# GNN kernel: adjacency-tile construction rebuilt from bf16 three-part quads to single fp32 one-hot matmuls, with its tables, iotas and semaphores

A Trainium2 kernel in raw Bass, reviewed for correctness before it was run.

## The reference

~~~python
import numpy as np
import jax
import jax.numpy as jnp
def _softmax(x, axis=-1):
    return jax.nn.softmax(x, axis=axis)
def _gelu(x):
    return jax.nn.gelu(x, approximate=True)
def _silu(x):
    return jax.nn.silu(x)
def _sigmoid(x):
    return jax.nn.sigmoid(x)
def _layernorm(x, axis=-1, eps=1e-05):
    m = jnp.mean(x, axis=axis, keepdims=True)
    v = jnp.var(x, axis=axis, keepdims=True)
    return (x - m) / jnp.sqrt(v + eps)
def _scatter_add(tgt, idx, src, axis=0):
    return tgt.at[idx].add(src)
def _segment_sum(src, seg, n):
    return jax.ops.segment_sum(src, seg, n)
kernel_name = 'mk_gnn_preln_d2_gnn_r8_89a80f'
def setup_inputs(seed: int=0):
    np.random.seed(seed)
    _w = jnp.asarray
    def _rec_inputs():
        import jax
        import jax.numpy as jnp
        _gk = jax.random.key(seed)
        x = -0.0005121 + 1.001 * jax.random.normal(jax.random.fold_in(_gk, 1), (6250, 64), jnp.float32)
        _s = jax.random.randint(jax.random.fold_in(_gk, 2), (100000,), 0, 6250, jnp.int32)
        _d = jax.random.randint(jax.random.fold_in(_gk, 3), (100000,), 0, 6250, jnp.int32)
        _loop = jnp.arange(6250, dtype=jnp.int32)
        src = jnp.concatenate([_s, _d, _loop])
        dst = jnp.concatenate([_d, _s, _loop])
        _o = jnp.argsort(dst, stable=True)
        src = src[_o]
        dst = dst[_o]
        edge_attr_64 = 0.000189758 + 1.00013 * jax.random.normal(jax.random.fold_in(_gk, 11), (206250, 64), jnp.float32)
        edge_weight = jax.random.uniform(jax.random.fold_in(_gk, 13), (206250,), jnp.float32, 0.0, 0.999998)
        return (x, src, dst, edge_attr_64, edge_weight)
    x, src, dst, edge_attr_64, edge_weight = _rec_inputs()
    def _L0_gnn_setup():
        import jax, jax.numpy as jnp
        import numpy as np
        N, E = (6250, 100000)
        NODE_D, EDGE_D, HID = (64, 64, 64)
        key = jax.random.key(seed)
        ks = jax.random.split(key, 12)
        node_features = jax.random.normal(ks[0], (N, NODE_D), dtype=jnp.float32)
        edge_index = jax.random.randint(ks[1], (2, E), 0, N, dtype=jnp.int64)
        edge_features = jax.random.normal(ks[2], (E, EDGE_D), dtype=jnp.float32)
        s = 0.05
        W1 = jax.random.normal(ks[3], (NODE_D + EDGE_D, HID), dtype=jnp.float32) * s
        b1 = jax.random.normal(ks[4], (HID,), dtype=jnp.float32) * s
        W2 = jax.random.normal(ks[5], (HID, HID), dtype=jnp.float32) * s
        b2 = jax.random.normal(ks[6], (HID,), dtype=jnp.float32) * s
        U1 = jax.random.normal(ks[7], (NODE_D + HID, HID), dtype=jnp.float32) * s
        c1 = jax.random.normal(ks[8], (HID,), dtype=jnp.float32) * s
        U2 = jax.random.normal(ks[9], (HID, NODE_D), dtype=jnp.float32) * s
        c2 = jax.random.normal(ks[10], (NODE_D,), dtype=jnp.float32) * s
        return {'node_features': node_features, 'edge_index': edge_index, 'edge_features': edge_features, 'W1': W1, 'b1': b1, 'W2': W2, 'b2': b2, 'U1': U1, 'c1': c1, 'U2': U2, 'c2': c2}
    _L0_gnn_all = _L0_gnn_setup()
    _L0_gnn_in = {k: v for k, v in _L0_gnn_all.items() if k in ('W1', 'b1', 'W2', 'b2', 'U1', 'c1', 'U2', 'c2')}
    del _L0_gnn_all
    def _L1_gnn_setup():
        import jax, jax.numpy as jnp
        import numpy as np
        N_NODES = 6250
        N_EDGES = 100000
        D_FEAT = 64
        key = jax.random.key(seed)
        k1, k2, k3 = jax.random.split(key, 3)
        x = jax.random.normal(k1, (N_NODES, D_FEAT), dtype=jnp.float32)
        eidx = jax.random.randint(k2, (2, N_EDGES), 0, N_NODES, dtype=jnp.int64)
        enorm = jax.random.uniform(k3, (N_EDGES,), dtype=jnp.float32)
        return {'x': x, 'eidx': eidx, 'enorm': enorm}
    _L1_gnn_all = _L1_gnn_setup()
    _L1_gnn_in = {k: v for k, v in _L1_gnn_all.items() if k in ()}
    del _L1_gnn_all
    return {'x': x, 'src': src, 'dst': dst, 'edge_attr_64': edge_attr_64, 'edge_weight': edge_weight, 'L0_gnn_W1': _L0_gnn_in['W1'], 'L0_gnn_b1': _L0_gnn_in['b1'], 'L0_gnn_W2': _L0_gnn_in['W2'], 'L0_gnn_b2': _L0_gnn_in['b2'], 'L0_gnn_U1': _L0_gnn_in['U1'], 'L0_gnn_c1': _L0_gnn_in['c1'], 'L0_gnn_U2': _L0_gnn_in['U2'], 'L0_gnn_c2': _L0_gnn_in['c2']}
def reference(x, src, dst, edge_attr_64, edge_weight, L0_gnn_W1, L0_gnn_b1, L0_gnn_W2, L0_gnn_b2, L0_gnn_U1, L0_gnn_c1, L0_gnn_U2, L0_gnn_c2):
    import jax
    import jax.numpy as jnp
    def _L0_gnn_ref(node_features, edge_index, edge_features, W1, b1, W2, b2, U1, c1, U2, c2):
        import jax, jax.numpy as jnp
        import numpy as np
        N, E = (6250, 100000)
        NODE_D, EDGE_D, HID = (64, 64, 64)
        src = edge_index[0]
        dst = edge_index[1]
        src_features = node_features[src]
        msg_input = jnp.concatenate([src_features, edge_features], axis=-1)
        h = jax.nn.relu(msg_input @ W1 + b1)
        messages = h @ W2 + b2
        aggregated = jax.ops.segment_sum(messages, dst, num_segments=node_features.shape[0])
        update_input = jnp.concatenate([node_features, aggregated], axis=-1)
        g = jax.nn.relu(update_input @ U1 + c1)
        new_node_features = g @ U2 + c2
        return new_node_features
    def _L1_gnn_ref(x, eidx, enorm):
        import jax, jax.numpy as jnp
        import numpy as np
        N_NODES = 6250
        N_EDGES = 100000
        D_FEAT = 64
        sidx, tidx = (eidx[0], eidx[1])
        message = x[sidx] * enorm[:, None]
        res = jax.ops.segment_sum(message, tidx, num_segments=x.shape[0])
        return res
    edge_index = jnp.stack([src, dst])
    h = jnp.maximum(_layernorm(x, axis=-1), 0.0)
    x = x + _L0_gnn_ref(h, edge_index, edge_attr_64, L0_gnn_W1, L0_gnn_b1, L0_gnn_W2, L0_gnn_b2, L0_gnn_U1, L0_gnn_c1, L0_gnn_U2, L0_gnn_c2)
    h = jnp.maximum(_layernorm(x, axis=-1), 0.0)
    x = x + _L1_gnn_ref(h, edge_index, edge_weight)
    return x
_drawn_inputs = setup_inputs
def setup_inputs(seed=0):
    import zlib
    import numpy as np
    out = dict(_drawn_inputs(seed))
    spreads = {}
    factors = {'edge_attr_64': 3.034, 'L0_gnn_c1': 4.032, 'L0_gnn_b1': 2.75}
    for name, (base, spread) in spreads.items():
        noise = np.random.default_rng([zlib.crc32(name.encode()), seed]).standard_normal(out[name].shape)
        drawn = base * np.exp(spread * noise) if base else spread * noise
        out[name] = jnp.asarray(drawn.astype(out[name].dtype))
    for name, factor in factors.items():
        out[name] = (out[name] * factor).astype(out[name].dtype)
    return out
~~~

## The kernel before

This version passed the check below.

Parts that the change does not touch are left out, as marked.

~~~python
from contextlib import ExitStack
import concourse.bass as bass
from concourse import mybir
ALU = mybir.AluOpType
ACT = mybir.ActivationFunctionType
F32 = mybir.dt.float32
I32 = mybir.dt.int32
BF16 = mybir.dt.bfloat16
F16 = mybir.dt.float16
AX_X = mybir.AxisListType.X
ds = bass.ds
P = 128
D = 64
T = 8
GE = P * T
W = 40
RING = 3
TWO = 2
NP = 125
BLK = 5
CN = NP * BLK
BC = BLK * D
WT = 6
PARTS = 3
FAR = -20000.0
ROUND = 12582912.0
SLACK = 31.0
STAGE = 4
SPLIT = 3
PIECES = 10
SLOTS = 4
ALONE = 6
def steps(eng, count, unroll, body):
    assert count % unroll == 0
    for slot in range(unroll):
        body(slot, slot)
    with eng.Fori(1, count // unroll) as turn:
        for slot in range(unroll):
            body(turn * unroll + slot, slot)
def piped(eng, count, unroll, stages, between=None, alone=None):
    assert count % unroll == 0
    longest = max(lag for lag, _ in stages)
    alone = alone or -(-max(longest, 1) // unroll) * unroll
# ... lines 44 to 54 left out
    for c in range(count, count + longest):
        step(c, c % unroll)
def unrolled(count, stages, at, between):
    for c in range(count + max(lag for lag, _ in stages)):
        if c == at:
# ... lines 60 to 84 left out
def build(nc, x, src, dst, edge_attr, edge_weight, w1, b1, w2, b2, u1, c1, u2, c2, out):
    N = x.shape[0]
    E = src.shape[0]
    NB = N // NP
    CHUNKS = NB // BLK
    FULL = E // GE
    GROUPS = FULL + 1
    OVERLAP = FULL * GE - (E - GE)
    HALF = (GROUPS // 2 + 1, GROUPS // 2 - 1)
    BATCHES = GROUPS // 2
    TILES = GROUPS * T
    COLS = 2 * T * WT
    GC = T * WT
    ROW = NB * GC
    KEYS = NB * WT
    PARAMETERS = 9
    WINDOWS = -(-N // W)
# ... lines 102 to 104 left out
    SUMMED = [min(GROUPS, -int(-(CN * (c + 1) + SLACK) // per_group) + 1) for c in range(CHUNKS)]
    READY = [SUMMED[c] + 6 for c in range(CHUNKS)]
# ... lines 107 to 114 left out
    FIRST_PIECE = [sum(len(pieces(i)) for i in range(b)) for b in range(BATCHES + 1)]
    LAST_BATCH = [(SUMMED[c] - 1) // 2 for c in range(CHUNKS)]
    table1 = nc.dram_tensor("table1", (N, D), F32, kind="Internal").ap()
    table2 = nc.dram_tensor("table2", (N, D), F32, kind="Internal").ap()
    adjacency = [nc.dram_tensor(f"adjacency{h}", (HALF[h], P, ROW), F32, kind="Internal").ap() for h in range(2)]
    partial = nc.dram_tensor("partial", (BATCHES, P, COLS), F32, kind="Internal").ap()
    with ExitStack() as ctx:
        def sb(name, shape, dt=F32):
            return ctx.enter_context(nc.sbuf_tensor(name, shape, dt))
        def psum(name, shape):
            return ctx.enter_context(nc.psum_tensor(name, shape, F32))
        def sem(name):
            return ctx.enter_context(nc.semaphore(name))
# ... lines 128 to 141 left out
        t_stage = sb("t_stage", [D + 1, 2, CN])
        stage = sb("stage", [P, max(STAGE * ROW, 10 * GE)])
        tiles = stage[:, 0:STAGE * ROW].rearrange("p (s h c) -> p s h c", s=STAGE, h=NB)
        early = stage[:, 0:10 * GE].rearrange("g (k h e) -> g k h e", k=5, h=2)
        wgt_g = early[:, 0]
# ... lines 147 to 151 left out
        key_g = early[:, 4]
        piece = stage[:, 0:PIECES * 4 * BLK * GC].rearrange("p (s w) -> p s w", s=PIECES)
        t_base = sb("t_base", [P, 2, T])
        t_max = sb("t_max", [P, 2, T])
# ... lines 156 to 158 left out
        t_bad = sb("t_bad", [P, 2, T])
        base = sb("base", [P, 2])
        least = sb("least", [P, 2])
        bad = sb("bad", [P, 2 * T + 2])
        bad_all = sb("bad_all", [P, 1])
        fast_f = sb("fast_f", [P, 1])
        fast_i = sb("fast_i", [P, 1], I32)
        base_row = sb("base_row", [1, GROUPS], I32)
        t_cols = sb("t_cols", [P, 2, P])
        col_off = sb("col_off", [P, 2, GC])
        node_off = sb("node_off", [P, BATCHES])
        idx = sb("idx", [P, GROUPS, T], I32)
        rel = sb("rel", [P, GROUPS, T])
        key = sb("key", [P, GROUPS, T], F16)
        lo = sb("lo", [P, GROUPS, T], F16)
        part = [sb(f"part{k}", [P, GROUPS, T], BF16) for k in range(PARTS)]
        rings = sb("rings", [P, 3 * TWO * T * D + TWO * T * (D + 1)])
        eaT = rings[:, 0:TWO * T * D].rearrange("p (s a e) -> p s a e", s=TWO, e=P)
        pre = rings[:, TWO * T * D:2 * TWO * T * D].rearrange("p (s t f) -> p s t f", s=TWO, f=D)
        lo_g = rings[:, 0:2 * GE].rearrange("g (h e) -> g h e", h=2)
        ea_ring = rings[:, 2 * TWO * T * D:3 * TWO * T * D].rearrange("p (s f) -> p s f", s=TWO)
        hid = rings[:, 3 * TWO * T * D:].rearrange("p (s t f) -> p s t f", s=TWO, f=D + 1)
        rows = sb("rows", [P, RING, T, D])
        hot = sb("hot", [P, TWO, T, W])
        h_stage = hot[0:NP, :, :, :].rearrange("p s t w -> p (s t w)").rearrange("p (s f) -> p s f", s=2)
        key_now = sb("key_now", [P, T])
        QW = 2 * P
        KW = 2 * KEYS
        bld = sb("bld", [P, 2 * (QW + PARTS * QW + KW)])
        bld_bf = bld[:, :].bitcast(BF16)
        assert 2 * GROUPS * T <= 2 * (QW + PARTS * QW + KW) and PIECES * 4 * BLK * GC <= STAGE * ROW
        def quad(at, n):
            return bld_bf[:, 2 * at:2 * at + 4 * n].rearrange("p (e t) -> p e t", t=4)
        hot_eq = [quad(s * QW, P) for s in range(2)]
        hot_w = [[quad(2 * QW + s * (PARTS * QW + KW) + k * QW, P) for k in range(PARTS)] for s in range(2)]
        hot_key = [bld_bf[:, 2 * at:2 * at + 4 * KEYS].rearrange("p (t c) -> p t c", t=4)
                   for at in (2 * QW + PARTS * QW, 2 * QW + 2 * PARTS * QW + KW)]
        wgt = bld[:, 0:GROUPS * T].rearrange("p (g t) -> p g t", t=T)
        w_left = bld[:, GROUPS * T:2 * GROUPS * T].rearrange("p (g t) -> p g t", t=T)
        s_back = bld[:, 0:SLOTS * COLS].rearrange("p (s c) -> p s c", s=SLOTS)
        u_side = bld[:, 512:512 + 2 * P].rearrange("p (s c) -> p s c", s=2)
        u_turn = bld[:, 768:768 + 2 * D].rearrange("p (s f) -> p s f", s=2)
        place_hot = bld[:, 896:896 + 4 * W].rearrange("p (s c) -> p s c", s=2)
        iota_key = sb("iota_key", [P, KEYS], F16)
        iota_lo = sb("iota_lo", [P, P, 4], F16)
        s_stage = sb("s_stage", [P, 2, COLS])
        ident = sb("ident", [P, P])
        ones = sb("ones", [P, P])
        iota = sb("iota", [P, 2 * W])
        eps = sb("eps", [P, 1])
        w1a = sb("w1a", [D + 1, D])
        w1b2 = sb("w1b2", [P, P])
        w2b = sb("w2b", [D + 1, D])
        w2bT = sb("w2bT", [D, D + 1])
        w2u = sb("w2u", [D + 1, D])
        u1a = sb("u1a", [D + 1, D])
        u1b = sb("u1b", [D, D])
# ... lines 216 to 221 left out
        mid_bank = pair[1][:, 1, :]
        build_bank = [pair[2][:, 0, :], pair[2][:, 1, :], pair[3][:, 0, :]]
        u_bank = [pair[3][:, 1, 0:COLS], pair[3][:, 0, 0:COLS]]
        turn_bank = pair[2][:, 0, 0:D]
        add_bank = pair[2][0:D, 1, 0:2 * W]
        def wide(slot):
            return pair[slot][0:D, :, :].rearrange("f b n -> f (b n)")[:, 0:BLK * P].rearrange(
                "f (b n) -> f b n", n=P)
        def tall(slot):
            return pair[2][0:NP, slot, 0:BC]
        x_loaded = [sem(f"x_loaded{c}") for c in range(CHUNKS)]
        w1_loaded = sem("w1_loaded")
# ... lines 234 to 237 left out
        consts_set = sem("consts_set")
        iotas_set = sem("iotas_set")
        twice_made = sem("twice_made")
        pool_step = sem("pool_step")
# ... lines 242 to 255 left out
        bad_summed = sem("bad_summed")
        bad_counted = sem("bad_counted")
        fast_made = sem("fast_made")
        base_turned = sem("base_turned")
        base_made = sem("base_made")
        rel_made = sem("rel_made")
        rel_masked = sem("rel_masked")
        key_made = sem("key_made")
        key_masked = sem("key_masked")
        table_turned = sem("table_turned")
        kept_act = sem("kept_act")
        kept_dve = sem("kept_dve")
        w_split = sem("w_split")
        cols_made = sem("cols_made")
        cols_turned = sem("cols_turned")
        cols_kept = sem("cols_kept")
        w2_turned = sem("w2_turned")
        w2_kept = sem("w2_kept")
        w2u_made = sem("w2u_made")
        w2u_kept = sem("w2u_kept")
        ln_sum = sem("ln_sum")
        ln_mean = sem("ln_mean")
        ln_cent = sem("ln_cent")
        ln_sq = sem("ln_sq")
        ln_var = sem("ln_var")
# ... lines 281 to 286 left out
        t1_staged = sem("t1_staged")
        t1_stored = [sem(f"t1_stored{s}") for s in range(2)]
        gathered = [sem(f"gathered{s}") for s in range(RING)]
        ea_loaded = [sem(f"ea_loaded{s}") for s in range(TWO)]
        ea_turned = sem("ea_turned")
        eaT_kept = sem("eaT_kept")
        q_made = sem("q_made")
        pre_made = sem("pre_made")
        hid_made = sem("hid_made")
        hot_made = sem("hot_made")
        acc_added = sem("acc_added")
        group_done = sem("group_done")
        eq_made = sem("eq_made")
        quad_made = sem("quad_made")
        tile_built = sem("tile_built")
        tile_kept = sem("tile_kept")
        adj_stored = [sem(f"adj_stored{s}") for s in range(STAGE)]
        direct_done = sem("direct_done")
        direct_kept = sem("direct_kept")
        s_stored = [sem(f"s_stored{s}") for s in range(2)]
        g_made = sem("g_made")
        g_staged = sem("g_staged")
        up_made = sem("up_made")
        x1_made = sem("x1_made")
        h2_staged = sem("h2_staged")
        acc2_cleared = sem("acc2_cleared")
        pads_cleared = sem("pads_cleared")
        piece_loaded = [sem(f"piece_loaded{s}") for s in range(PIECES)]
        s_loaded = [sem(f"s_loaded{s}") for s in range(SLOTS)]
        piece_used = sem("piece_used")
# ... lines 317 to 335 left out
        def chunked(t, c):
            return t[:, ds(c * BC, BC)]
        def by_block(ap):
            return ap.rearrange("p (b f) -> p b f", f=D)
        def of_chunk(ap, c):
            return ap[:, ds(c * BLK, BLK)]
        def spread(ap, n):
            return ap.rearrange("p (b o) -> p b o", o=1).to_broadcast([ap.shape[0], ap.shape[1], n])
        def edge_row(place):
# ... lines 345 to 369 left out
        def _(sp):
# ... lines 371 to 384 left out
            def store_adjacency(g):
# ... lines 386 to 388 left out
                sp.dma_start(dram[at, :, skip:ROW], stage[:, g % STAGE * ROW + skip:(g % STAGE + 1) * ROW]
                             ).then_inc(adj_stored[g % STAGE], 16)
            def store_partial(b):
                n = direct_upto(b)
# ... lines 393 to 399 left out
            def load_piece(b, n, low, high):
                slot = n % PIECES
                if n >= PIECES:
                    sp.wait_ge(piece_used, n - PIECES + 1)
                width = (high - low) * BLK * GC
                dram, at = kept_group(2 * b)
                sp.dma_start(piece[:, slot, 0:2 * width].rearrange("p (g w) -> p g w", g=2),
                             dram[at:at + 2, :, low * BLK * GC:high * BLK * GC].rearrange("g p w -> p g w")).then_inc(piece_loaded[slot], 16)
            def store_out(c, slot):
                wait_step(sp, out_staged, c)
# ... lines 410 to 422 left out
            def fast_end():
                sp.wait_ge(direct_kept, direct_upto(BATCHES - 1))
                for s in range(STAGE):
                    sp.wait_ge(adj_stored[s], 16 * len(range(s, GROUPS, STAGE)))
                for s in range(2):
                    n = direct_upto(BATCHES - 1)
# ... lines 429 to 458 left out
        def _(pool):
# ... lines 460 to 464 left out
            pool.affine_select(out=ident[:, :], in_=ident[:, :], compare_op=ALU.not_equal, fill=1.0, base=0,
                               pattern=[[-1, P]], channel_multiplier=1).then_inc(consts_set, 1)
            pool.iota(iota[:, :], [[1, 2 * W]], base=0, channel_multiplier=0,
                      allow_small_or_imprecise_dtypes=True).then_inc(consts_set, 1)
            pool.memset(bad[:, :], 0.0).then_inc(consts_set, 1)
            pool.memset(t_stage[:, :, :], 1.0).then_inc(consts_set, 1)
# ... lines 471 to 479 left out
            for t in (t_base, t_max, t_min):
                pool.memset(t[:, :, :], 0.0).then_inc(consts_set, 1)
            pool.memset(base[:, :], 0.0).then_inc(consts_set, 1)
            pool.iota(least[:, :], [[HALF[0], 2]], base=-1, channel_multiplier=1,
                      allow_small_or_imprecise_dtypes=True).then_inc(consts_set, 1)
            pool.memset(t_cols[:, :, :], FAR).then_inc(consts_set, 1)
            pool.iota(col_off[:, :, :], [[W, 2], [0, T], [1, WT]], base=0, channel_multiplier=0,
                      allow_small_or_imprecise_dtypes=True).then_inc(consts_set, 1)
            pool.wait_ge(consts_set, 13)
            pool.memset(hT[D:D + 1, :], 1.0).then_inc(ones_set, 1)
            pool.wait_ge(ones_set, 1)
            pool.memset(acc1[:, :], 0.0).then_inc(consts_set, 1)
            pool.memset(hid[:, :, :, D:D + 1], 1.0).then_inc(consts_set, 1)
            pool.iota(iota_key[:, :], [[1, KEYS]], base=0, channel_multiplier=0,
                      allow_small_or_imprecise_dtypes=True).then_inc(iotas_set, 1)
            pool.iota(iota_lo[:, :, :], [[1, P], [0, 4]], base=0, channel_multiplier=0,
                      allow_small_or_imprecise_dtypes=True).then_inc(iotas_set, 1)
            pool.wait_ge(src_loaded, 80)
            for h in range(2):
                n = HALF[h]
                pool.tensor_copy(src_f[0:n, h, :], src_i[0:n, h, :]).then_inc(src_made, 1)
            for h in range(2):
                n = HALF[h]
                pool.wait_ge(src_made, h + 1)
                pool.tensor_scalar(hi_g[0:n, h, :], src_f[0:n, h, :], (NP - 1) / 2.0, 1.0 / NP, ALU.subtract,
                                   ALU.mult).then_inc(hi_made, 1)
            for h in range(2):
                n = HALF[h]
                pool.wait_ge(hi_made, h + 1)
                pool.tensor_scalar(hi_g[0:n, h, :], hi_g[0:n, h, :], ROUND, None, ALU.add).then_inc(hi_made, 1)
            for h in range(2):
                n = HALF[h]
                pool.wait_ge(hi_made, h + 3)
                pool.tensor_scalar(hi_g[0:n, h, :], hi_g[0:n, h, :], -ROUND, None, ALU.add).then_inc(hi_made, 1)
            def gather(table, g, slot):
                for t in range(T):
                    pool.indirect_dma_start(
                        out=rows[:, slot, t, :], out_offset=None, in_=table,
                        in_offset=bass.IndirectOffsetOnAxis(ap=idx[:, g, t:t + 1], axis=0),
                    ).then_inc(gathered[slot], 16)
            def gather1(g):
                if g >= RING:
                    pool.wait_ge(pre_made, g - RING + 1)
                gather(table1, g, g % RING)
            def gather2(g):
                if g >= RING:
                    pool.wait_ge(group_done, GROUPS + g - RING + 1)
                gather(table2, g, g % RING)
            pool.wait_ge(consts_set, 15)
            pool.wait_ge(iotas_set, 2)
            pool.wait_ge(ones_set, 1)
            pool.wait_ge(kept_act, 4)
            for s in range(2):
                pool.wait_ge(t1_stored[s], 16 * CHUNKS // 2)
            for g in range(GROUPS):
                gather1(g)
            pool.wait_ge(pre_made, GROUPS)
            pool.wait_ge(fast_made, 2)
            fast = pool.value_load(fast_i[0:1, 0:1], min_val=0, max_val=1)
            with pool.If(fast > 0):
                pool.nop()
            with pool.Else():
# ... lines 542 to 546 left out
        def _(act):
            def square(n):
                def body(c, slot):
                    wait_step(act, ln_cent, c + (n - 1) * CHUNKS)
                    act.activation(sq[:, slot, :], chunked(cent, c), ACT.Square).then_inc(ln_sq, 1)
                return body
            def root(n):
                def body(c, slot):
                    wait_step(act, ln_var, c + (n - 1) * CHUNKS)
                    act.activation(of_chunk(std, c), of_chunk(var, c), ACT.Sqrt, bias=eps[0:NP, :],
                                   scale=1.0 / D).then_inc(ln_std, 1)
                return body
            load_groups(act, src_i, src, src_loaded)
            load_groups(act, dst_i, dst, dst_loaded)
# ... lines 561 to 604 left out
            def keep_tile(g, t):
                i = g * T + t
                if t == 0 and g >= STAGE:
                    act.wait_ge(adj_stored[g % STAGE], 16 * (g // STAGE))
                    wait_count(act, direct_done, direct_upto((g - STAGE) // 2))
                act.wait_ge(tile_built, i + 1)
                act.copy(tiles[:, g % STAGE, :, t * WT:(t + 1) * WT],
                         build_bank[i % 3][:, 0:KEYS].rearrange("p (h w) -> p h w", w=WT)).then_inc(tile_kept, 1)
            def keep_partial(b):
                n = direct_upto(b)
# ... lines 615 to 700 left out
        def _(pe):
# ... lines 702 to 748 left out
            pe.wait_ge(w2_kept, 1)
            pe.matmul(pair[3][0:D + 1, 1, 0:D], w2bT[:, :], u1b[:, :], start=True, stop=True).then_inc(w2u_made, 1)
            pe.wait_ge(w2u_kept, 1)
            pe.wait_ge(bad_made, 3)
            pe.matmul(pair[3][:, 0, 0:2 * T + 2], ones[:, :], bad[:, :], start=True, stop=True).then_inc(bad_summed, 1)
            pe.wait_ge(cols_made, 1)
            pe.wait_ge(t1_staged, CHUNKS)
# ... lines 756 to 784 left out
            def make_q(g, slot, bank):
                wait_step(pe, eaT_kept, g)
                for a in range(T // 2):
                    last = pe.matmul(bank[:, a * P:(a + 1) * P], eaT[:, slot, a, :], w1b2[:, :],
                                     start=True, stop=True)
                last.then_inc(q_made, 1)
            def segment(out, lhs, slot, hot_slot, m):
                for t in range(T):
                    last = pe.matmul(out[0:m, 0:W], lhs[:, slot, t, 0:m], hot[:, hot_slot, t, :],
                                     start=(t == 0), stop=(t == T - 1))
                return last
            def sum_hid(g, slot):
                wait_step(pe, hot_made, g)
                wait_step(pe, hid_made, g)
                wait_step(pe, acc_added, g - 1)
                segment(sum_bank, hid, slot, slot, D + 1).then_inc(group_done, 1)
            def build_tile(g, t):
                i = g * T + t
                q, u = i // 4, i % 4
                if u == 0:
                    pe.wait_ge(quad_made, q + 1)
                wait_count(pe, tile_kept, i - 2)
                for k in range(PARTS):
                    last = pe.matmul(build_bank[i % 3][:, 0:KEYS], hot_w[q % 2][k][:, :, u], hot_key[q % 2][:, u, :],
                                     start=(k == 0), stop=(k == PARTS - 1))
                last.then_inc(tile_built, 1)
            def direct(b, half):
                many = ready_for(b) * BLK
                low, high = (0, many // 2) if half == 0 else (many // 2, many)
                if half == 0:
                    pe.wait_ge(tile_kept, (2 * b + 2) * T)
                    pe.wait_ge(h2_staged, ready_for(b))
                    wait_count(pe, direct_kept, direct_upto(b) - 1)
                slot = 2 * b % STAGE
                for h in range(low, high):
                    last = pe.matmul(half_of(u_bank[0], h), h2[:, h * D:(h + 1) * D], tiles[0:NP, slot:slot + 2, h, :],
                                     start=(h < 2), stop=(h >= many - 2))
                if half == 1:
# ... lines 823 to 834 left out
            def make_up(c):
                pe.wait_ge(g_staged, 2 * c + 2)
                for b in range(BLK):
                    last = pe.matmul(mid_bank[0:NP, b * D:(b + 1) * D], t_stage[:, 0, b * NP:(b + 1) * NP],
                                     u2_s[:, :], start=True, stop=True)
# ... lines 840 to 870 left out
            def multiply(b):
# ... lines 872 to 878 left out
                for i, (low, high) in enumerate(pieces(b)):
                    n = FIRST_PIECE[b] + i
                    slot = n % PIECES
                    pe.wait_ge(piece_loaded[slot], 16 * (n // PIECES + 1))
                    if b == 0 and high == CHUNKS:
                        pe.wait_ge(h2_staged, CHUNKS)
# ... lines 885 to 890 left out
            def turn_u(b):
                pe.wait_ge(u_kept, b + 1)
                wait_count(pe, u_turn_kept, b)
                pe.matmul(turn_bank, u_side[:, b % 2, :], twice[:, :], start=True, stop=True).then_inc(u_turned, 1)
            def put(b):
                pe.wait_ge(u_turn_kept, b + 1)
                pe.wait_ge(place_made, b + 1)
                wait_count(pe, acc2_added, 2 * b)
                pe.matmul(add_bank, u_turn[:, b % 2, :], place_hot[:, b % 2, :], start=True,
                          stop=True).then_inc(f_made, 1)
            def turn_sums(c):
                pe.wait_ge(acc2_added, 2 * (LAST_BATCH[c] + 1))
# ... lines 903 to 973 left out
        def _(dve):
            def centre(n):
                def body(c, slot):
# ... lines 977 to 980 left out
                    dve.tensor_scalar(of_chunk(mean, c), of_chunk(row_sum, c), 1.0 / D, None,
                                      ALU.mult).then_inc(ln_mean, 1)
                    wait_step(dve, ln_mean, k)
                    dve.tensor_tensor(by_block(chunked(cent, c)), by_block(chunked(x_all, c)),
                                      spread(of_chunk(mean, c), D), ALU.subtract).then_inc(ln_cent, 1)
                return body
            def variance(n):
# ... lines 988 to 991 left out
            def normalise(n, c, to, staged):
# ... lines 993 to 996 left out
                dve.scalar_tensor_tensor(out=by_block(to), in0=by_block(chunked(cent, c)), scalar=0.0,
                                         in1=spread(of_chunk(rstd, c), D), op0=ALU.max,
                                         op1=ALU.mult).then_inc(staged, 1)
            def stage_h(c, slot):
                wait_step(dve, h_turned, c - 2)
# ... lines 1002 to 1005 left out
            unrolled(CHUNKS, ((1, variance(1)), (0, centre_x), (1, stage_h)), 0, lambda: None)
            def tiled(ap):
                return ap.rearrange("g (t e) -> g t e", t=T)
            dve.wait_ge(consts_set, 13)
            dve.wait_ge(dst_loaded, 80)
            for h in range(2):
                n = HALF[h]
                dve.tensor_copy(t_base[0:n, h, :], tiled(dst_i[0:n, h, :])[:, :, 0]).then_inc(t_base_made, 1)
                dve.tensor_copy(base[0:n, h:h + 1], dst_i[0:n, h, 0:1]).then_inc(base_begun, 1)
            for h in range(2):
                n = HALF[h]
                dve.wait_ge(t_base_made, h + 1)
                dve.tensor_tensor(tiled(key_g[0:n, h, :]), tiled(dst_i[0:n, h, :]), spread(t_base[0:n, h, :], P),
                                  ALU.subtract).then_inc(t_rel_made, 1)
            for h in range(2):
                n = HALF[h]
# ... lines 1022 to 1025 left out
            for h in range(2):
                dve.tensor_scalar(t_off[:, h, :], t_base[:, h, :], base[:, h:h + 1], None,
                                  ALU.subtract).then_inc(t_off_made, 1)
            dve.tensor_scalar(least[:, :], least[:, :], per_group, SLACK - 1.0, ALU.mult,
                              ALU.subtract).then_inc(least_made, 1)
            dve.wait_ge(t_range_made, 4)
            dve.tensor_scalar(t_bad[:, :, :], t_min[:, :, :], 0.0, None, ALU.is_lt).then_inc(t_bad_made, 1)
            dve.wait_ge(t_off_made, 2)
            dve.tensor_tensor(t_end[:, :, :], t_off[:, :, :], t_max[:, :, :], ALU.add).then_inc(t_off_made, 1)
# ... lines 1035 to 1057 left out
            for h in range(2):
                n = HALF[h]
                dve.wait_ge(hi_made, 5 + h)
                dve.scalar_tensor_tensor(out=lo_g[0:n, h, :], in0=hi_g[0:n, h, :], scalar=-float(NP),
                                         in1=src_f[0:n, h, :], op0=ALU.mult, op1=ALU.add).then_inc(lo_made, 1)
            for h in range(2):
                n = HALF[h]
# ... lines 1065 to 1077 left out
            dve.wait_ge(bad_counted, 1)
            dve.tensor_scalar(fast_f[:, :], bad_all[:, :], 0.5, None, ALU.is_lt).then_inc(fast_made, 1)
            dve.wait_ge(fast_made, 1)
            dve.tensor_copy(fast_i[:, :], fast_f[:, :]).then_inc(fast_made, 1)
            dve.tensor_scalar(base[:, :], base[:, :], fast_f[:, :], None, ALU.mult).then_inc(base_set, 1)
            dve.tensor_tensor(twice[:, :], ident[:, 0:D], ident[:, D:P], ALU.add).then_inc(twice_made, 1)
            dve.wait_ge(base_set, 1)
            for h in range(2):
                n = HALF[h]
                dve.tensor_scalar(rel_g[0:n, h, :], dst_i[0:n, h, :], base[0:n, h:h + 1], None,
                                  ALU.subtract).then_inc(rel_masked if h else rel_made, 1)
                if h == 0:
                    dve.wait_ge(rel_made, 1)
                    dve.memset(rel_g[0:1, 0, 0:OVERLAP], FAR).then_inc(rel_masked, 1)
            def keep(j, to):
                h, q = j // 2 % 2, j % 2
                g0, n = first_of(h), HALF[h]
                dve.wait_ge(table_turned, j + 1)
                dve.tensor_copy(to[:, g0:g0 + n, 4 * q:4 * q + 4],
                                pair[3][:, j % 2, :].rearrange("p (t g) -> p g t", g=P)[:, 0:n, :]).then_inc(kept_dve, 1)
            for j in range(12, 16):
                keep(j, key)
            for j in range(16, 20):
                keep(j, rel)
            dve.wait_ge(kept_act, 12)
            dve.tensor_copy(part[0][:, :, :], wgt).then_inc(w_split, 1)
            dve.wait_ge(w_split, 1)
            dve.tensor_tensor(w_left, wgt, part[0][:, :, :], ALU.subtract).then_inc(w_split, 1)
            dve.wait_ge(w_split, 2)
            dve.tensor_copy(part[1][:, :, :], w_left).then_inc(w_split, 1)
            dve.wait_ge(w_split, 3)
            dve.tensor_tensor(w_left, w_left, part[1][:, :, :], ALU.subtract).then_inc(w_split, 1)
            dve.wait_ge(w_split, 4)
            dve.tensor_copy(part[2][:, :, :], w_left).then_inc(w_split, 1)
            dve.wait_ge(base_made, 1)
            dve.wait_ge(kept_dve, 8)
            dve.wait_ge(w_split, 5)
            dve.wait_ge(iotas_set, 2)
            dve.wait_ge(consts_set, 15)
            fast = dve.value_load(fast_i[0:1, 0:1], min_val=0, max_val=1)
            iota_bc = iota[:, 0:W].rearrange("p (o w) -> p o w", o=1).to_broadcast([P, T, W])
            def over_window(ap):
                return ap.rearrange("p (t o) -> p t o", o=1).to_broadcast([P, T, W])
            def over(ap, n):
                return ap.rearrange("p (o t) -> p o t", o=1).to_broadcast([P, n, 4])
            def at_group(table, g):
                return table[:, g, :] if isinstance(g, int) else table[:, ds(g, 1), :].rearrange("p o t -> p (o t)")
            def add_product(g, place, bank):
                slot = place % TWO
                gathered_wait(dve, g, place % RING, 0)
                wait_step(dve, q_made, g)
                wait_step(dve, hid_made, g - TWO)
                dve.tensor_tensor(pre[:, slot, :, :], rows[:, place % RING, :, :],
                                  bank.rearrange("p (t f) -> p t f", f=D), ALU.add).then_inc(pre_made, 1)
            def make_hot(g):
                wait_step(dve, group_done, g - TWO)
                dve.tensor_tensor(hot[:, g % TWO, :, :], iota_bc, over_window(rel[:, g, :]),
                                  ALU.is_equal).then_inc(hot_made, 1)
            def add_sums(g):
                start = dve.value_load(base_row[0:1, g:g + 1], min_val=0, max_val=N)
                to = acc1[:, ds(start, W)]
                wait_step(dve, group_done, g)
                wait_step(dve, acc_added, g - 1)
                dve.tensor_tensor(to, to, sum_bank[0:D + 1, 0:W], ALU.add).then_inc(acc_added, 1)
            def make_quad(q):
                g, t = q // 2, q % 2 * 4
                wait_count(dve, tile_built, 4 * (q - 1))
                dve.tensor_tensor(hot_eq[q % 2], iota_lo[:, :, :], over(lo[:, g, t:t + 4], P), ALU.is_equal).then_inc(eq_made, 1)
                for u in range(4):
                    dve.tensor_scalar(hot_key[q % 2][:, u, :], iota_key[:, :], key[:, g, t + u:t + u + 1], None,
                                      ALU.is_equal)
                dve.wait_ge(eq_made, q + 1)
                for k in range(PARTS):
                    last = dve.tensor_tensor(hot_w[q % 2][k], hot_eq[q % 2], over(part[k][:, g, t:t + 4], P), ALU.mult)
                last.then_inc(quad_made, 1)
            def add_up(c, up):
                wait_step(dve, up_made, c)
                dve.tensor_tensor(chunked(x_all, c), chunked(x_all, c), up, ALU.add).then_inc(x1_made, 1)
                wait_step(dve, x1_made, c)
            def stage_h2(c, slot):
                normalise(2, c, chunked(row_all, c), h2_staged)
            def fast_groups():
                make_quad(0)
                make_quad(1)
                for s in range(GROUPS + 6):
                    if s < GROUPS:
                        add_product(s, s, q_bank)
                        make_hot(s)
                    if 1 <= s <= GROUPS:
                        add_sums(s - 1)
                    for q in (2 * s + 2, 2 * s + 3):
                        if q < 2 * GROUPS:
                            make_quad(q)
                    for c in range(CHUNKS):
                        if s == SUMMED[c] + 3:
                            add_up(c, mid_bank[0:NP, 0:BC])
                            centre(2)(c, 0)
                        if s == SUMMED[c] + 4:
                            variance(2)(c, 0)
                        if s == SUMMED[c] + 5:
                            stage_h2(c, 0)
            def put(b):
                for o in range(2):
                    start = dve.value_load(base_row[0:1, 2 * b + o:2 * b + o + 1], min_val=0, max_val=N)
                    to = acc2[:, ds(start, W)]
# ... lines 1183 to 1186 left out
            def fast_end():
                dve.wait_ge(tile_built, TILES)
                dve.memset(bld[:, 512:512 + 2 * P], 0.0).then_inc(pads_cleared, 1)
                dve.wait_ge(acc2_cleared, CHUNKS)
                for i in range(BATCHES + 4):
                    if i < BATCHES:
                        wait_count(dve, f_made, i - 1)
                        dve.tensor_scalar(place_hot[:, i % 2, :], iota[:, :], node_off[:, i:i + 1], None,
                                          ALU.is_equal).then_inc(place_made, 1)
                    if 2 <= i <= BATCHES + 1:
                        put(i - 2)
# ... lines 1198 to 1202 left out
            def windows(acc, m, g, done, weigh):
# ... lines 1204 to 1206 left out
                with dve.Fori(0, WINDOWS) as k:
                    dve.wait_ge(key_moved, moved0 + k + 1)
                    dve.tensor_tensor(hot[:, 0, :, :], iota_bc, over_window(key_now[:, :]),
                                      ALU.is_equal).then_inc(whot_made, 1)
                    dve.wait_ge(whot_made, n0 + k + 1)
                    if weigh:
                        dve.tensor_tensor(hot[:, 0, :, :], hot[:, 0, :, :], over_window(at_group(wgt, g)),
                                          ALU.mult).then_inc(whot_weighed, 1)
                    dve.tensor_scalar(key_now[:, :], key_now[:, :], -float(W), None,
                                      ALU.add).then_inc(key_moved, 1)
# ... lines 1217 to 1245 left out
_INS = ['x', 'src', 'dst', 'edge_attr_64', 'edge_weight', 'L0_gnn_W1', 'L0_gnn_b1', 'L0_gnn_W2', 'L0_gnn_b2',
        'L0_gnn_U1', 'L0_gnn_c1', 'L0_gnn_U2', 'L0_gnn_c2']
def kernel(**inputs):
# ... lines 1249 to 1254 left out
    for name in _INS:
        a = _np.ascontiguousarray(inputs[name])
        arrays[f"in_{name}_dram"] = a
        args.append(nc.dram_tensor(f"in_{name}_dram", a.shape, _mybir.dt.from_np(a.dtype), kind="ExternalInput").ap())
    shape = _np.asarray(inputs['x']).shape
    args.append(nc.dram_tensor("out_0_dram", shape, _mybir.dt.float32, kind="ExternalOutput").ap())
# ... lines 1261 to 1264 left out
~~~

## The change

The change builds each 128x300 adjacency tile with one fp32 matmul instead of three bf16 matmuls over a split edge weight. For each tile, VectorE makes a weighted one-hot of `lo` with a fused compare-and-multiply and a plain one-hot of `key`, placed in an eight-slot ring that runs four tiles ahead of the groups. The weight split, the quad buffers and `iota_lo` go away. `key`, `lo` and `wgt` become fp32 tables, and one semaphore, `tile_hot`, replaces `eq_made` and `quad_made`.

~~~diff
--- before.py
+++ after.py
@@ -4,10 +4,8 @@
 ALU = mybir.AluOpType
 ACT = mybir.ActivationFunctionType
 F32 = mybir.dt.float32
 I32 = mybir.dt.int32
-BF16 = mybir.dt.bfloat16
-F16 = mybir.dt.float16
 AX_X = mybir.AxisListType.X
 ds = bass.ds
 P = 128
 D = 64
@@ -20,13 +18,14 @@
 BLK = 5
 CN = NP * BLK
 BC = BLK * D
 WT = 6
-PARTS = 3
 FAR = -20000.0
 ROUND = 12582912.0
 SLACK = 31.0
 STAGE = 4
+HOTS = 8
+AHEAD = 4
 SPLIT = 3
 PIECES = 10
 SLOTS = 4
 ALONE = 6
@@ -168,11 +167,11 @@
         col_off = sb("col_off", [P, 2, GC])
         node_off = sb("node_off", [P, BATCHES])
         idx = sb("idx", [P, GROUPS, T], I32)
         rel = sb("rel", [P, GROUPS, T])
-        key = sb("key", [P, GROUPS, T], F16)
-        lo = sb("lo", [P, GROUPS, T], F16)
-        part = [sb(f"part{k}", [P, GROUPS, T], BF16) for k in range(PARTS)]
+        key = sb("key", [P, GROUPS, T])
+        lo = sb("lo", [P, GROUPS, T])
+        wgt = sb("wgt", [P, GROUPS, T])
         rings = sb("rings", [P, 3 * TWO * T * D + TWO * T * (D + 1)])
         eaT = rings[:, 0:TWO * T * D].rearrange("p (s a e) -> p s a e", s=TWO, e=P)
         pre = rings[:, TWO * T * D:2 * TWO * T * D].rearrange("p (s t f) -> p s t f", s=TWO, f=D)
         lo_g = rings[:, 0:2 * GE].rearrange("g (h e) -> g h e", h=2)
@@ -181,27 +180,17 @@
         rows = sb("rows", [P, RING, T, D])
         hot = sb("hot", [P, TWO, T, W])
         h_stage = hot[0:NP, :, :, :].rearrange("p s t w -> p (s t w)").rearrange("p (s f) -> p s f", s=2)
         key_now = sb("key_now", [P, T])
-        QW = 2 * P
-        KW = 2 * KEYS
-        bld = sb("bld", [P, 2 * (QW + PARTS * QW + KW)])
-        bld_bf = bld[:, :].bitcast(BF16)
-        assert 2 * GROUPS * T <= 2 * (QW + PARTS * QW + KW) and PIECES * 4 * BLK * GC <= STAGE * ROW
-        def quad(at, n):
-            return bld_bf[:, 2 * at:2 * at + 4 * n].rearrange("p (e t) -> p e t", t=4)
-        hot_eq = [quad(s * QW, P) for s in range(2)]
-        hot_w = [[quad(2 * QW + s * (PARTS * QW + KW) + k * QW, P) for k in range(PARTS)] for s in range(2)]
-        hot_key = [bld_bf[:, 2 * at:2 * at + 4 * KEYS].rearrange("p (t c) -> p t c", t=4)
-                   for at in (2 * QW + PARTS * QW, 2 * QW + 2 * PARTS * QW + KW)]
-        wgt = bld[:, 0:GROUPS * T].rearrange("p (g t) -> p g t", t=T)
-        w_left = bld[:, GROUPS * T:2 * GROUPS * T].rearrange("p (g t) -> p g t", t=T)
+        bld = sb("bld", [P, HOTS * (P + KEYS)])
+        assert PIECES * 4 * BLK * GC <= STAGE * ROW
+        hot_w = bld[:, 0:HOTS * P].rearrange("p (s e) -> p s e", s=HOTS)
+        hot_key = bld[:, HOTS * P:].rearrange("p (s c) -> p s c", s=HOTS)
         s_back = bld[:, 0:SLOTS * COLS].rearrange("p (s c) -> p s c", s=SLOTS)
         u_side = bld[:, 512:512 + 2 * P].rearrange("p (s c) -> p s c", s=2)
         u_turn = bld[:, 768:768 + 2 * D].rearrange("p (s f) -> p s f", s=2)
         place_hot = bld[:, 896:896 + 4 * W].rearrange("p (s c) -> p s c", s=2)
-        iota_key = sb("iota_key", [P, KEYS], F16)
-        iota_lo = sb("iota_lo", [P, P, 4], F16)
+        iota_key = sb("iota_key", [P, KEYS])
         s_stage = sb("s_stage", [P, 2, COLS])
         ident = sb("ident", [P, P])
         ones = sb("ones", [P, P])
         iota = sb("iota", [P, 2 * W])
@@ -264,9 +253,8 @@
         key_masked = sem("key_masked")
         table_turned = sem("table_turned")
         kept_act = sem("kept_act")
         kept_dve = sem("kept_dve")
-        w_split = sem("w_split")
         cols_made = sem("cols_made")
         cols_turned = sem("cols_turned")
         cols_kept = sem("cols_kept")
         w2_turned = sem("w2_turned")
@@ -295,10 +283,9 @@
         hid_made = sem("hid_made")
         hot_made = sem("hot_made")
         acc_added = sem("acc_added")
         group_done = sem("group_done")
-        eq_made = sem("eq_made")
-        quad_made = sem("quad_made")
+        tile_hot = sem("tile_hot")
         tile_built = sem("tile_built")
         tile_kept = sem("tile_kept")
         adj_stored = [sem(f"adj_stored{s}") for s in range(STAGE)]
         direct_done = sem("direct_done")
@@ -491,11 +478,8 @@
             pool.memset(acc1[:, :], 0.0).then_inc(consts_set, 1)
             pool.memset(hid[:, :, :, D:D + 1], 1.0).then_inc(consts_set, 1)
             pool.iota(iota_key[:, :], [[1, KEYS]], base=0, channel_multiplier=0,
                       allow_small_or_imprecise_dtypes=True).then_inc(iotas_set, 1)
-            pool.iota(iota_lo[:, :, :], [[1, P], [0, 4]], base=0, channel_multiplier=0,
-                      allow_small_or_imprecise_dtypes=True).then_inc(iotas_set, 1)
-            pool.wait_ge(src_loaded, 80)
             for h in range(2):
                 n = HALF[h]
                 pool.tensor_copy(src_f[0:n, h, :], src_i[0:n, h, :]).then_inc(src_made, 1)
             for h in range(2):
@@ -525,9 +509,9 @@
                 if g >= RING:
                     pool.wait_ge(group_done, GROUPS + g - RING + 1)
                 gather(table2, g, g % RING)
             pool.wait_ge(consts_set, 15)
-            pool.wait_ge(iotas_set, 2)
+            pool.wait_ge(iotas_set, 1)
             pool.wait_ge(ones_set, 1)
             pool.wait_ge(kept_act, 4)
             for s in range(2):
                 pool.wait_ge(t1_stored[s], 16 * CHUNKS // 2)
@@ -799,16 +783,12 @@
                 wait_step(pe, acc_added, g - 1)
                 segment(sum_bank, hid, slot, slot, D + 1).then_inc(group_done, 1)
             def build_tile(g, t):
                 i = g * T + t
-                q, u = i // 4, i % 4
-                if u == 0:
-                    pe.wait_ge(quad_made, q + 1)
+                pe.wait_ge(tile_hot, i + 1)
                 wait_count(pe, tile_kept, i - 2)
-                for k in range(PARTS):
-                    last = pe.matmul(build_bank[i % 3][:, 0:KEYS], hot_w[q % 2][k][:, :, u], hot_key[q % 2][:, u, :],
-                                     start=(k == 0), stop=(k == PARTS - 1))
-                last.then_inc(tile_built, 1)
+                pe.matmul(build_bank[i % 3][:, 0:KEYS], hot_w[:, i % HOTS, :], hot_key[:, i % HOTS, :], start=True,
+                          stop=True).then_inc(tile_built, 1)
             def direct(b, half):
                 many = ready_for(b) * BLK
                 low, high = (0, many // 2) if half == 0 else (many // 2, many)
                 if half == 0:
@@ -1099,28 +1079,16 @@
                 keep(j, key)
             for j in range(16, 20):
                 keep(j, rel)
             dve.wait_ge(kept_act, 12)
-            dve.tensor_copy(part[0][:, :, :], wgt).then_inc(w_split, 1)
-            dve.wait_ge(w_split, 1)
-            dve.tensor_tensor(w_left, wgt, part[0][:, :, :], ALU.subtract).then_inc(w_split, 1)
-            dve.wait_ge(w_split, 2)
-            dve.tensor_copy(part[1][:, :, :], w_left).then_inc(w_split, 1)
-            dve.wait_ge(w_split, 3)
-            dve.tensor_tensor(w_left, w_left, part[1][:, :, :], ALU.subtract).then_inc(w_split, 1)
-            dve.wait_ge(w_split, 4)
-            dve.tensor_copy(part[2][:, :, :], w_left).then_inc(w_split, 1)
             dve.wait_ge(base_made, 1)
             dve.wait_ge(kept_dve, 8)
-            dve.wait_ge(w_split, 5)
-            dve.wait_ge(iotas_set, 2)
+            dve.wait_ge(iotas_set, 1)
             dve.wait_ge(consts_set, 15)
             fast = dve.value_load(fast_i[0:1, 0:1], min_val=0, max_val=1)
             iota_bc = iota[:, 0:W].rearrange("p (o w) -> p o w", o=1).to_broadcast([P, T, W])
             def over_window(ap):
                 return ap.rearrange("p (t o) -> p t o", o=1).to_broadcast([P, T, W])
-            def over(ap, n):
-                return ap.rearrange("p (o t) -> p o t", o=1).to_broadcast([P, n, 4])
             def at_group(table, g):
                 return table[:, g, :] if isinstance(g, int) else table[:, ds(g, 1), :].rearrange("p o t -> p (o t)")
             def add_product(g, place, bank):
                 slot = place % TWO
@@ -1138,37 +1106,33 @@
                 to = acc1[:, ds(start, W)]
                 wait_step(dve, group_done, g)
                 wait_step(dve, acc_added, g - 1)
                 dve.tensor_tensor(to, to, sum_bank[0:D + 1, 0:W], ALU.add).then_inc(acc_added, 1)
-            def make_quad(q):
-                g, t = q // 2, q % 2 * 4
-                wait_count(dve, tile_built, 4 * (q - 1))
-                dve.tensor_tensor(hot_eq[q % 2], iota_lo[:, :, :], over(lo[:, g, t:t + 4], P), ALU.is_equal).then_inc(eq_made, 1)
-                for u in range(4):
-                    dve.tensor_scalar(hot_key[q % 2][:, u, :], iota_key[:, :], key[:, g, t + u:t + u + 1], None,
-                                      ALU.is_equal)
-                dve.wait_ge(eq_made, q + 1)
-                for k in range(PARTS):
-                    last = dve.tensor_tensor(hot_w[q % 2][k], hot_eq[q % 2], over(part[k][:, g, t:t + 4], P), ALU.mult)
-                last.then_inc(quad_made, 1)
+            def make_tile(i):
+                g, t = i // T, i % T
+                wait_count(dve, tile_built, i - HOTS + 1)
+                dve.tensor_scalar(hot_w[:, i % HOTS, :], iota_key[:, 0:P], lo[:, g, t:t + 1], wgt[:, g, t:t + 1],
+                                  ALU.is_equal, ALU.mult)
+                dve.tensor_scalar(hot_key[:, i % HOTS, :], iota_key[:, :], key[:, g, t:t + 1], None,
+                                  ALU.is_equal).then_inc(tile_hot, 1)
             def add_up(c, up):
                 wait_step(dve, up_made, c)
                 dve.tensor_tensor(chunked(x_all, c), chunked(x_all, c), up, ALU.add).then_inc(x1_made, 1)
                 wait_step(dve, x1_made, c)
             def stage_h2(c, slot):
                 normalise(2, c, chunked(row_all, c), h2_staged)
             def fast_groups():
-                make_quad(0)
-                make_quad(1)
+                for i in range(AHEAD):
+                    make_tile(i)
                 for s in range(GROUPS + 6):
                     if s < GROUPS:
                         add_product(s, s, q_bank)
                         make_hot(s)
                     if 1 <= s <= GROUPS:
                         add_sums(s - 1)
-                    for q in (2 * s + 2, 2 * s + 3):
-                        if q < 2 * GROUPS:
-                            make_quad(q)
+                    for i in range(s * T + AHEAD, (s + 1) * T + AHEAD):
+                        if i < TILES:
+                            make_tile(i)
                     for c in range(CHUNKS):
                         if s == SUMMED[c] + 3:
                             add_up(c, mid_bank[0:NP, 0:BC])
                             centre(2)(c, 0)
~~~

## The check

The check is the build for the chip, then a run in the instruction-level simulator with its race detector on. The run must end, and the outputs must be finite and agree with the reference within bounds. The ways it can end:

A. it passes
B. a data race: two accesses to the same memory (SBUF, PSUM or DRAM) that nothing orders, a PSUM bank conflict among them
C. a semaphore race: a wait that different increments can meet, or an increment or clear that is not ordered with a wait and can change what the wait sees
D. deadlock or hang: instructions wait on each other for ever, whether the build finds the cycle, the simulator stops, or the run times out
E. NaN or inf turns up in an output or on the way
F. wrong values: finite, but they differ from the reference by more than the check allows
G. a read of memory that was never written or still holds another tile's data, or an access out of bounds
H. the build refuses the kernel: no space, an operand or instruction that the hardware rules do not allow, or a check of the builder such as low-precision accumulation
I. the chip stops the program with an error

## The review, before the run

**Tile ring `bld` (`hot_w`, `hot_key`).** DVE writes slot `i % HOTS` and PE reads it.
- PE waits `pe.wait_ge(tile_hot, i + 1)`. The increment sits on the second `tensor_scalar`, behind the `hot_w` write on the same in-order engine. The old code likewise left its `hot_key` writes without an increment of their own.
- For reuse, tile i overwrites tile i-8 and waits `tile_built >= i - 7`, so tile i-8 has been consumed. Safe.

**Later tenants of `bld`.**
- `s_back` (0:384) now overlies `hot_w` slots 0 to 2, which PE reads. SP's `fast_end` waits for every `adj_stored`. Those stores follow `tile_kept`, hence `tile_built`.
- `u_side` and `place_hot` are written after `dve.wait_ge(tile_built, TILES)`. Safe.

**PSUM.** `build_bank[i % 3]` is guarded by `wait_count(pe, tile_kept, i - 2)`. One start/stop matmul of 300 fp32 fits a 512-value bank.

**Progress.**
- At DVE step s the last tile made is 8s+11, which waits `tile_built >= 8s+4`. The old quads waited for 8s+8, so that side is looser.
- The lead fell from a whole group to four tiles. PE must therefore not build t >= 4 of group s before `sum_hid(s-1)`. The order of PE's loop is not shown. `SPLIT = 3` would fit under four tiles ahead if it splits the builds there. Some deadlock risk remains.

**Semaphore counts.** `iotas_set` now has one increment, and both visible waits ask for 1. `w_split`, `eq_made` and `quad_made` have no visible users left. `kept_act >= 12`, `kept_dve >= 8` and `consts_set >= 15` still precede the first `make_tile`.

**Operands and numerics.** Both pointer scalars, `lo` and `wgt`, are fp32 `[P, 1]`. `iota_key[:, 0:P]` covers `lo` in 0..124. fp32 weights are no less accurate than a three-part bf16 split.

**Space.** `key` and `lo` add 6464 bytes per partition and `wgt` replaces the parts for -3232. `bld` adds 704, `iota_key` adds 600 and `iota_lo` gives back 1024. The net is about +3.5 KB. The total cannot be settled from the visible allocations, so a small build risk stays.

**Least trusted: Pool's read of `src_i`.** Along with the `iota_lo` fill, the edit deletes `pool.wait_ge(src_loaded, 80)`. The next statement is unchanged: `pool.tensor_copy(src_f[0:n, h, :], src_i[0:n, h, :]).then_inc(src_made, 1)`.
- `src_i` is filled by DMAs issued on ACT: `load_groups(act, src_i, src, src_loaded)`. The old wait of 80 equals five completions of 16.
- The waits visible earlier in Pool are `consts_set >= 13` and `ones_set >= 1`. Both count Pool's own memsets and iotas, so neither says anything about ACT's DMAs.
- `iotas_set` never ordered the load either. The wait was separate from the iota it stood beside.
- `src_made`, `hi_made` and `lo_made` come after the copy and cannot order it. DVE's `dst_loaded >= 80` covers the other table on another engine.
- The Trainium skill's DMA page says data has landed only once the full completion increment has arrived. Here Pool never looks at that semaphore.

In simulated time the load may well win. Before the copy, Pool memsets a full `hT` row and `acc1`, each roughly 6250 elements per partition, or about 5 µs apiece at one element per cycle. The numbers would then come out right, and an uninitialised read is less likely. The DMA write and the Pool read of `src_i` still have no happens-before edge, which the race detector reports. If the load lost, Pool would read unwritten bytes and the gather indices would be garbage.

A 4%, B 81%, C 1%, D 5%, E 1%, F 2%, G 3%, H 3%, I 0%

Forecast: B

## The result

The version failed with a data race.

~~~text
RaceCondition: Single-core race (core 0)
READ(stage) without proper synchronization with prior op WRITE(stage) that updates src_loaded to 16, but this READ only waited on src_loaded >= 0. The prior op is SDMA packets on HWDGE queue of Activation (qActDynamicHW) engines 0,1,2,3,4,5,6,7,8,9,10,11,12,13,14,15 (#0 on engine 0).
Prior Instruction I-12195 : ACT DMACopy out=[dt.int32@stage_set+14336:[[10240, 96], [1, 1024]]] in=[dt.int32@in_src_dram_set:[[1024, 96], [1, 1024]]] queue=qActDynamicHW mode=Copy oob_is_err=True cce_op=AluOpType.bypass single_packet=False ant_dge_precooked=True  update:S[src_loaded]+=16
Current Instruction I-2061 :  PL TensorCopy out=[dt.float32@stage_set+6144:[[10240, 102], [1, 1024]]] in=[dt.int32@stage_set+4096:[[10240, 102], [1, 1024]]]  update:S[src_made]++1
~~~

## The repair

A later version passed the same check. Against the failing version:

~~~diff
--- before.py
+++ after.py
@@ -473,18 +473,19 @@
             pool.iota(col_off[:, :, :], [[W, 2], [0, T], [1, WT]], base=0, channel_multiplier=0,
                       allow_small_or_imprecise_dtypes=True).then_inc(consts_set, 1)
             pool.wait_ge(consts_set, 13)
             pool.memset(hT[D:D + 1, :], 1.0).then_inc(ones_set, 1)
             pool.wait_ge(ones_set, 1)
             pool.memset(acc1[:, :], 0.0).then_inc(consts_set, 1)
             pool.memset(hid[:, :, :, D:D + 1], 1.0).then_inc(consts_set, 1)
             pool.iota(iota_key[:, :], [[1, KEYS]], base=0, channel_multiplier=0,
                       allow_small_or_imprecise_dtypes=True).then_inc(iotas_set, 1)
+            pool.wait_ge(src_loaded, 80)
             for h in range(2):
                 n = HALF[h]
                 pool.tensor_copy(src_f[0:n, h, :], src_i[0:n, h, :]).then_inc(src_made, 1)
             for h in range(2):
                 n = HALF[h]
                 pool.wait_ge(src_made, h + 1)
                 pool.tensor_scalar(hi_g[0:n, h, :], src_f[0:n, h, :], (NP - 1) / 2.0, 1.0 / NP, ALU.subtract,
                                    ALU.mult).then_inc(hi_made, 1)
             for h in range(2):
~~~

## Why

**The fault.** The edit removed these two adjacent statements from Pool's program:

`pool.iota(iota_lo[:, :, :], [[1, P], [0, 4]], base=0, channel_multiplier=0, allow_small_or_imprecise_dtypes=True).then_inc(iotas_set, 1)`
`pool.wait_ge(src_loaded, 80)`

Only the first belonged to the old tile scheme. The second protected the statement that follows, which stayed: `pool.tensor_copy(src_f[0:n, h, :], src_i[0:n, h, :]).then_inc(src_made, 1)`.

`src_i` is filled by DMAs that ACT issues, `load_groups(act, src_i, src, src_loaded)`. After the edit, the waits printed ahead of the copy in Pool's program are `consts_set` 13 and `ones_set` 1. The message reports that the read "only waited on src_loaded >= 0", so no other path ordered the two accesses either.

**Reading the message.**
- E = 206250 and GE = 1024 give FULL = 201, GROUPS = 202 and HALF = (102, 100).
- ROW = 50 * 48 = 2400, so `stage` is max(4 * 2400, 10240) = 10240 elements wide. `early` cuts that row into ten blocks of 1024.
- The Pool read starts at 4096, which is k = 2, h = 0. It covers 102 partitions, which is HALF[0].
- The Pool write starts at 6144, which is k = 3, h = 0. This is therefore the copy of the h = 0 trip, the first of the two.
- The DMA destination starts at 14336 = 10240 + 4096, which is partition 1, column 4096, for 96 partitions. It fills partitions 1 to 96 of the same 1024 columns that the copy reads on partitions 0 to 101.
- "updates src_loaded to 16" makes this the first increment of that semaphore. A wait for 80 at 16 per DMA stands for five completions.

The race detector asks whether a wait orders the two accesses. It found none and stopped the run. `src_made`, `hi_made` and `lo_made` come after the copy, so they cannot supply the order.

**The repair.** Its only line puts `pool.wait_ge(src_loaded, 80)` back in front of the copy loop. Pool now waits for 80 again. If `load_groups` issues five loads, as that count implies, every load counted on that semaphore has landed before either the h = 0 or the h = 1 copy starts. This is a real order between writer and reader, so it cures the fault and does not merely quiet the check.

**What has nothing to do with it.** The repaired version keeps the rest of the edit and passes: the fp32 tables, `make_tile`, `tile_hot`, the eight-slot ring with four tiles ahead, the larger `bld`, and `iotas_set` at 1. Dropping `iota_lo` was sound. That pass also settles the review's remaining doubts about deadlock and space.

**Not settled.** The message does not say whether the DMA had already landed in simulated time when Pool read, nor what values were read. The body of `load_groups` is left out, so the number and shapes of the other loads are not visible. Whether the detector would also have named the h = 1 copy or another load is not run.

## On a chip

Yes, it could do harm: the Trainium skill's page "DMA: Bandwidth & Descriptors" says the data is known to have landed only at the full semaphore count, and in the code Pool never looks at that count before it reads `src_i`. If Pool came first, it would convert old bytes of `stage` into `src_f`, from which `hi_g` and `lo_g` are computed, and the result could be wrong. How often the load would lose on a chip is not run.

## The review in hindsight

The review named the right place and letter. The deciding step was to treat the deleted wait apart from the deleted iota ("The wait was separate from the iota it stood beside"), then to list Pool's visible earlier waits and see that both count Pool's own work. It also checked that the semaphores after the copy come too late to help.

One consequence went further than the printed code: "the gather indices would be garbage". The visible lines lead from `src_f` to `hi_g` and `lo_g`. How `idx` is filled is left out, so damage to the gather was assumed. Damage to `lo_g` follows directly from the `scalar_tensor_tensor` with `in1=src_f[0:n, h, :]`.

The guess that the load may win in simulated time, about 5 µs for each memset, is neither confirmed nor refuted by the message. It bore on the choice between B and G. It was not needed to find the missing order, since the detector judges order and not arrival.

## What to carry to other kernels

When a change deletes a buffer together with the code that fills it, check each deleted wait on its own: find the later accesses it protected, and see whether any of them is still there. List the waits that remain ahead of each such access on its own engine, and ask whether any of them counts the writer's completion, directly or through another semaphore. Data that a DMA loads, whichever engine issued it, needs every reader ordered behind the DMA's completion (here its full count), even when slow work ahead of the read makes it likely that the data has arrived.
